# A change to a kernel

A Trainium2 kernel in raw Bass. Each change is traced through the code before it is run; then its result is given, and at the end why.

## The inputs

The reference program's inputs, by name, type and shape:

~~~text
dense_ctx: float32 [1024, 16]
ids: int32 [1024, 39]
tbl_0: float32 [1250, 16]
tbl_1: float32 [12500, 16]
tbl_2: float32 [125000, 16]
tbl_3: float32 [1000, 16]
tbl_4: float32 [125000, 16]
tbl_5: float32 [1250, 16]
tbl_6: float32 [125000, 16]
tbl_7: float32 [1250, 16]
tbl_8: float32 [125000, 16]
tbl_9: float32 [1000, 16]
tbl_10: float32 [125000, 16]
tbl_11: float32 [1250, 16]
tbl_12: float32 [125000, 16]
tbl_13: float32 [125000, 16]
tbl_14: float32 [1250, 16]
tbl_15: float32 [1250, 16]
tbl_16: float32 [125000, 16]
tbl_17: float32 [1000, 16]
tbl_18: float32 [125000, 16]
tbl_19: float32 [1000, 16]
tbl_20: float32 [12500, 16]
tbl_21: float32 [1000, 16]
tbl_22: float32 [1000, 16]
tbl_23: float32 [125000, 16]
tbl_24: float32 [1250, 16]
tbl_25: float32 [125000, 16]
tbl_26: float32 [125000, 16]
tbl_27: float32 [12500, 16]
tbl_28: float32 [1250, 16]
tbl_29: float32 [1000, 16]
tbl_30: float32 [1250, 16]
tbl_31: float32 [125000, 16]
tbl_32: float32 [125000, 16]
tbl_33: float32 [1250, 16]
tbl_34: float32 [1250, 16]
tbl_35: float32 [1000, 16]
tbl_36: float32 [12500, 16]
tbl_37: float32 [12500, 16]
tbl_38: float32 [1250, 16]
W_top1: float32 [208, 512]
b_top1: float32 [512]
W_top2: float32 [512, 256]
b_top2: float32 [256]
W_top3: float32 [256, 1]
L0_rec_W0: float32 [1521, 128]
L0_rec_W1: float32 [2496, 128]
~~~

## The kernel

This version passes the check below. Parts that the changes do not touch are left out, as marked.

~~~python
from contextlib import ExitStack
import numpy as np
import concourse.bass as bass
from concourse import mybir
ALU = mybir.AluOpType
ACT = mybir.ActivationFunctionType
AX = mybir.AxisListType
F32 = mybir.dt.float32
F32R = mybir.dt.float32r
BF16 = mybir.dt.bfloat16
I32 = mybir.dt.int32
P = 128
BATCH, FIELDS, DIM, MAPS = 1024, 39, 16, 128
NEXT = MAPS // 2
DENSE, TOP1, TOP2 = 16, 512, 256
BLOCKS = BATCH // P
QUARTERS = 4
TILES = BLOCKS * QUARTERS
DT = DIM // QUARTERS
BANK = 512
COLS = DT * P
PAIR = 2
WIDE = PAIR * COLS
PAIRS = FIELDS * (FIELDS + 1) // 2
FULL0 = PAIRS // P
REST = PAIRS - FULL0 * P
REST_AT = (0, 32, 64)
ROWS_R = REST_AT[-1] + REST
CH0 = FULL0 + 1
OWN = FULL0 - 1
PART = DIM - DT
CH1 = -(-FIELDS // 2)
FPAD = 2 * CH1
HALF = CH1 - 1
QUARTER = P // 4
SPREADS = ((QUARTER, NEXT, 0), (0, QUARTER, 1), (P - QUARTER, QUARTER, 1))
LOW_AT = 64
KR = LOW_AT + FPAD
TILE_EVENTS = "FVR0F0V0FHTVFFF"
FIRST_EVENTS = "FFR0F0F0FKTWFFF"
FIRST_TILES = 2
TOWER_AT = {1: (12, "M"), 2: (13, "N")}
AHEAD = {"F": 0, "H": 0, "K": 0, "V": 0, "W": 0, "0": 1, "R": 1, "T": 2}
LAYER0, LAYER1, SPLIT1, WHOLE, TOWER = "0R", "FHKVW", "HKVW", "0HKVW", "MNY"
HEAD_EVENTS = [("T", 0), ("R", 0), ("0", 0), ("0", 0), ("0", 0), ("T", 1)] + [("-", None)] * 3
TAIL_EVENTS = [("-", None)] * 6 + [(k, BLOCKS - 1) for k in TOWER]
RING = 4
XRING = 2
XSEL = 2
SLOTS = 2
NSPLIT = 8
NLOW = 7
NPROD = 10
FILL_LEAD = 3
MULT_LEAD = 4
ACT_LEAD = 2
ROUND_LEAD = 3
LOW0_LEAD = 0
LOW_LEAD = 1
LOWP_LEAD = 2
LAG0 = 3
LAG1 = 2
SPREAD_LEAD = 6
STORE_LAG = 3
RELU_LAG = 3
SUM_LAG = RELU_LAG + 3
DIRECT_PARTS, DIRECT_LAST = [(1, 14), (1, 15)], (2, 14)
CUR_PARTS, CUR_LAST = [(3, 6), (3, 13)], (0, 6)
FIRST_FIELDS = 20
LAY_OUT_AT = (24, 34)
GATHER_AT = (30, 54)
GATHER_END = 30
FIELD_PARTS = ((0, FIRST_FIELDS), (FIRST_FIELDS, FIELDS))
def layer_of(kind):
    return "1" if kind in LAYER1 else "0" if kind in LAYER0 else kind
def with_tower(tiles):
    found = []
    for q, events in enumerate(tiles):
        kinds = list(events)
        if q in TOWER_AT:
            at, kind = TOWER_AT[q]
            kinds.insert(at, kind)
        found.append("".join(kinds))
    return found
def block_events():
    return with_tower([TILE_EVENTS] * QUARTERS)
def first_block():
    return with_tower([FIRST_EVENTS] * FIRST_TILES + [TILE_EVENTS] * (QUARTERS - FIRST_TILES))
def plan():
    events, done = [], {}
    def add(kind, at):
        if kind in AHEAD and at >= TILES:
            return
        if kind in TOWER and at < 0:
            kind = "-"
        layer = layer_of(kind)
        if kind in "HKR":
            events.append((kind, at, FULL0 if kind == "R" else HALF - 1))
            return
        n = done.get((layer, at), 0)
        done[layer, at] = n + 1
        events.append((kind, at, PAIR * n))
    for kind, tile in HEAD_EVENTS:
        add(kind, tile)
    for t in range(TILES):
        kinds = first_block()[t] if t < QUARTERS else block_events()[t % QUARTERS]
        for kind in kinds:
            if kind == "M" and t // QUARTERS > 0:
                add("M", t // QUARTERS - 1)
            else:
                add(kind, t // QUARTERS - 1 if kind in TOWER else t + AHEAD[kind])
    for kind, b in TAIL_EVENTS:
        add(kind, b)
    return events
# ... lines 115 to 132 left out
    sel = np.zeros((KR, CH0, P), np.float32)
# ... lines 134 to 147 left out
def build(nc, ids, tables, sel_in, fold_in, w0a_in, w0b_in, w1_in, dense_in, top1_in, b1_in, top2_in, b2_in,
          top3_in, eye_in, out):
    events = plan()
    n_ev = len(events)
    head = len(HEAD_EVENTS)
    per_block = sum(map(len, block_events()))
    block_at = [head + per_block * b for b in range(BLOCKS)]
    counted = {"fills": "T" + LAYER0 + TOWER, "slots": "T" + LAYER0 + TOWER, "copies": "T", "steps0": LAYER0,
               "splits": LAYER0 + SPLIT1, "whole": WHOLE, "splits0": LAYER0, "splits1": SPLIT1, "steps1": LAYER1,
               "native": "FHK", "rounds": SPLIT1, "low_v": "0RKW", "low_p": "HV"}
    upto = {}
    for name, kinds in counted.items():
        n, upto[name] = 0, []
        for kind, _, _ in events:
# ... lines 162 to 165 left out
    split_chunks = sorted({c for kind, _, c in events if kind in "VW"})
    def through(name, e, i):
        return upto[name][e] + i * a_block[name]
    first, last, split_of = {}, {}, {}
    for e, (kind, tile, c) in enumerate(events):
        layer = layer_of(kind)
        first.setdefault((layer, tile), e)
        last[layer, tile] = e
        if kind in SPLIT1:
            split_of[tile] = e
    def opens(e):
        return first[layer_of(events[e][0]), events[e][1]] == e
    def closes(e):
        return last[layer_of(events[e][0]), events[e][1]] == e
    def prod(e):
        return (upto["steps1"][e] - 1) % NPROD
    def half(e):
        return (upto["splits"][e] - 1) % NSPLIT
    def lo(e):
        return (upto["whole"][e] - 1) % NLOW
    def slot_of(e):
        return slot[(upto["slots"][e] - 1) % SLOTS]
    def user_before(e, name, back):
        n = upto[name][e] - back
        return None if n < 1 else upto[name].index(n)
    with ExitStack() as ctx:
        def sb(name, shape, dt=F32):
            return ctx.enter_context(nc.sbuf_tensor(name, shape, dt))
        def sem(name):
            return ctx.enter_context(nc.semaphore(name))
# ... lines 196 to 198 left out
        rows_kept = sb("rows_kept", [P, DIM, FPAD])
        xrows = sb("xrows", [FPAD, XRING, COLS])
        xsel = sb("xsel", [KR, XSEL, COLS], F32R)
# ... lines 202 to 205 left out
        w0h = sb("w0h", [P, CH0, MAPS], F32R)
# ... lines 207 to 211 left out
        sel = sb("sel", [KR, CH0, P], F32R)
        fold = sb("fold", [P, CH0, FIELDS])
        eye = sb("eye", [P, P])
# ... lines 215 to 225 left out
        x_dram = nc.dram_tensor("x_dram", (RING, 2, CH1, COLS), F32, kind="Internal").ap()
# ... lines 227 to 230 left out
        psum = ctx.enter_context(nc.psum_tensor("psum", [P, 8, BANK], F32))
        slot = [psum[:, PAIR * s:PAIR * s + PAIR, :] for s in range(SLOTS)]
        acc = [psum[:, 4 + s, :] for s in range(2)]
        hid = psum[:, 6:8, :]
# ... lines 235 to 237 left out
        w1_loaded = sem("w1_loaded")
        sel_loaded = sem("sel_loaded")
        top_loaded = sem("top_loaded")
        gathered = [sem(f"gathered{n}") for n in range(2)]
        laid_out = [sem(f"laid_out{n}") for n in range(2)]
        setup_v = sem("setup_v")
        spread = [sem(f"spread{n}") for n in range(NPROD)]
        x_stored = [sem(f"x_stored{n}") for n in range(RING)]
# ... lines 246 to 248 left out
        sel_ready = sem("sel_ready")
        filled = sem("filled")
        copied = sem("copied")
        x_split = sem("x_split")
        high0_ready = sem("high0_ready")
        squared = sem("squared")
        multiplied = sem("multiplied")
# ... lines 256 to 258 left out
        split0_done = sem("split0_done")
# ... lines 260 to 274 left out
        def timeline(engine, slots_of):
            for e in range(-max(FILL_LEAD, SPREAD_LEAD), block_at[loop_from]):
                slots_of(e, 0)
            with engine.Fori(0, loop_to - loop_from) as i:
                for e in range(block_at[loop_from], block_at[loop_from + 1]):
                    slots_of(e, i)
            for e in range(block_at[loop_to], n_ev + SUM_LAG):
                slots_of(e, 0)
        def wait_low(engine, e, i):
            if events[e][0] in "HV":
                engine.wait_ge(low_p, through("low_p", e, i))
            else:
                engine.wait_ge(low_v, through("low_v", e, i))
        def wait_split(engine, e, i):
            if events[e][0] in LAYER0:
                engine.wait_ge(split0_done, through("splits0", e, i))
            else:
                engine.wait_ge(split1_done, through("splits1", e, i))
        def wait_read(engine, e, i):
            if events[e][0] == "F":
                engine.wait_ge(native_done, through("native", e, i))
            elif events[e][0] in "VW":
                wait_low(engine, e, i)
            else:
                wait_split(engine, e, i)
        def wait_halves(engine, e, i):
            was = user_before(e, "splits", NSPLIT)
            if was is not None:
                wait_split(engine, was, i)
        def kind_of(e):
            return events[e][0] if 0 <= e < n_ev else None
        def tile_slot(e):
            if e < head:
                return -1, -1, -1
            b, at = min((e - head) // per_block, BLOCKS), e - head
            at -= b * per_block
            for q, kinds in enumerate(block_events()):
                if at < len(kinds):
                    return b, q, at
                at -= len(kinds)
            return b, QUARTERS, at
# ... lines 316 to 319 left out
        def place_of(e):
            return (e - head) // per_block, (e - head) % per_block
        @block.sync
        def _(sp):
            def spread_x(e, i):
                _, tile, c = events[e]
                was = user_before(e, "steps1", NPROD)
                if was is not None:
                    wait_read(sp, was, i)
                if opens(e) and tile == 0:
                    sp.wait_ge(x_stored[0], 16)
                for at, n, h in SPREADS:
                    if at == P - QUARTER and closes(e) and tile + 1 < TILES:
                        sp.wait_ge(x_stored[(tile + 1) % RING], 16 * ((tile + 1) // RING + 1) + i * 16)
                    src = x_dram[tile % RING, h, c:c + PAIR, :]
                    sp.dma_start(products[at:at + n, prod(e), :].rearrange("p (n c) -> p n c", n=PAIR),
                                 src.partition_broadcast(n)).then_inc(spread[prod(e)], 16)
            def store_x(e, i):
                tile = events[e][1]
                sp.wait_ge(copied, through("copies", e, i))
                sp.dma_start(x_dram[tile % RING].rearrange("h n c -> (h n) c"),
                             xrows[:, tile % XRING, :]).then_inc(x_stored[tile % RING], 16)
            def load_dense(b, i):
                src = dense_in[b] if isinstance(i, int) else dense_in[bass.ds(b + i, 1)].rearrange("a d n -> (a d) n")
                sp.dma_start(feat_d[0:DENSE, :], src).then_inc(dense_loaded, 16)
            def slots_of(e, i):
                if kind_of(e - STORE_LAG) == "T":
                    store_x(e - STORE_LAG, i)
                if kind_of(e + SPREAD_LEAD) in tuple(LAYER1):
                    spread_x(e + SPREAD_LEAD, i)
                if kind_of(e - 1) == "M" and events[e - 1][1] + 1 < BLOCKS:
                    sp.wait_ge(filled, through("fills", e - 1, i))
                    load_dense(events[e - 1][1] + 1, i)
            sp.dma_start(ids_now[:], ids[0]).then_inc(ids_loaded, 16)
            sp.dma_start(stage_w0a, w0a_in).then_inc(w0_loaded, 16)
            sp.dma_start(stage_w0b, w0b_in).then_inc(w0_loaded, 16)
            sp.dma_start(fold[:], fold_in).then_inc(w0_loaded, 16)
            sp.dma_start(stage_sel, sel_in).then_inc(sel_loaded, 16)
            sp.dma_start(eye[:], eye_in).then_inc(sel_loaded, 16)
            sp.dma_start(w1[:].rearrange("p c m -> p (c m)"), w1_in).then_inc(w1_loaded, 16)
            sp.dma_start(ids_all[:], ids.rearrange("b p f -> p b f")).then_inc(all_loaded, 16)
            sp.dma_start(top1[:], top1_in).then_inc(top_loaded, 16)
            sp.dma_start(top2[:], top2_in).then_inc(top_loaded, 16)
            sp.dma_start(top3[:], top3_in).then_inc(top_loaded, 16)
            sp.dma_start(b1[:], b1_in).then_inc(top_loaded, 16)
            sp.dma_start(b2[:], b2_in).then_inc(top_loaded, 16)
            sp.wait_ge(setup_v, 1)
            load_dense(0, 0)
            timeline(sp, slots_of)
            sp.wait_ge(y_ready, BLOCKS + 1)
            sp.dma_start(out, y_row[:, P:]).then_inc(stored, 16)
            sp.wait_ge(stored, 16)
        @block.gpsimd
        def _(pool):
            def gather(f):
                pool.indirect_dma_start(rows[:, f * DIM:(f + 1) * DIM], None, tables[f],
                                        bass.IndirectOffsetOnAxis(ap=ids_now[:, f:f + 1],
                                                                  axis=0)).then_inc(gathered[f >= FIRST_FIELDS], 16)
            def low1(e, i):
                was = user_before(e, "whole", NLOW)
                if was is not None:
                    wait_split(pool, was, i)
                pool.wait_ge(rounded, through("rounds", e, i))
                pool.tensor_tensor(zl[:, lo(e), :], products[:, prod(e), :], zh[:, half(e), :].bitcast(F32),
                                   ALU.subtract).then_inc(low_p, 1)
            def low_last(e, i):
                was = user_before(e, "whole", NLOW)
                if was is not None:
                    wait_split(pool, was, i)
                pool.wait_ge(rounded, through("rounds", e, i))
                pool.tensor_tensor(zl[:, lo(e), 0:COLS], products[:, prod(e), COLS:WIDE],
                                   zh[:, half(e), 0:COLS].bitcast(F32), ALU.subtract).then_inc(low_p, 1)
            def free_slots(b, lo, hi):
                return [at for at in range(lo, hi) if kind_of(block_at[b] + at + LOWP_LEAD) not in ("H", "V")]
            def gathers_at(b, at):
                late = free_slots(1, GATHER_AT[0], per_block)
                early = free_slots(min(b, 1), 0, GATHER_END)
                before = 0 if b == 0 else len(late)
                if at in late and b + 2 < BLOCKS:
                    n, of = late.index(at), len(late) + len(free_slots(1, 0, GATHER_END))
                elif at in early and b + 1 < BLOCKS:
                    n, of = before + early.index(at), before + len(early)
                else:
                    return ()
                return range(FIELDS * n // of, FIELDS * (n + 1) // of)
            def slots_of(e, i):
                b, at = place_of(e)
                for part in range(2):
                    if e >= head and at == GATHER_AT[part] and b + 2 < BLOCKS:
                        pool.wait_ge(laid_out[part], b + 2 + i)
                if kind_of(e + LOWP_LEAD) == "H":
                    low_last(e + LOWP_LEAD, i)
                if kind_of(e + LOWP_LEAD) == "V":
                    low1(e + LOWP_LEAD, i)
                if e < head or b >= BLOCKS:
                    return
                for f in gathers_at(b, at):
                    gather(f)
            pool.wait_ge(ids_loaded, 16)
            for f in range(FIELDS):
                gather(f)
            pool.wait_ge(laid_out[0], 1)
            pool.wait_ge(laid_out[1], 1)
            timeline(pool, slots_of)
        @block.vector
        def _(dve):
            rows_df = rows[:].rearrange("p (f d) -> p d f", d=DIM)
            def lay_out(b, part, i):
                lo, hi = FIELD_PARTS[part]
                dve.wait_ge(gathered[part], 16 * (hi - lo) * (b + 1) + i * (16 * (hi - lo)))
                if b > 0:
                    dve.wait_ge(filled, through("fills", first["T", QUARTERS * b - 1], i))
                if b + 1 < BLOCKS:
                    at = (b + 1) * FIELDS + lo + i * FIELDS
                    flat = ids_all[:].rearrange("p b f -> p (b f)")
                    dve.tensor_copy(ids_now[:, lo:hi], flat[:, at:at + hi - lo] if isinstance(i, int) else
                                    flat[:, bass.ds(at, hi - lo)])
                if lo <= HALF < hi:
                    dve.tensor_copy(rows_kept[:, :, FIELDS:FPAD], rows_df[:, :, HALF:HALF + 1])
                dve.tensor_copy(rows_kept[:, :, lo:hi], rows_df[:, :, lo:hi]).then_inc(laid_out[part], 1)
            def split_x(e, i):
                tile = events[e][1]
                dve.wait_ge(copied, through("copies", e, i))
                dve.tensor_tensor(xsel[LOW_AT:KR, tile % XSEL, :], slot_of(e)[0:FPAD, 0, :],
                                  xsel[0:FPAD, tile % XSEL, :].bitcast(F32), ALU.subtract).then_inc(x_split, 1)
            def multiply(e, i):
                _, tile, _ = events[e]
                if opens(e):
                    dve.wait_ge(hid_ready, tile + 1 + i * QUARTERS)
                uses = sum(k in LAYER1 and prod(x) == prod(e) for x, (k, _, _) in enumerate(events[:e + 1]))
                dve.wait_ge(spread[prod(e)], 48 * uses + i * (48 * a_block["steps1"] // NPROD))
                to = products[:, prod(e), :].rearrange("p (a b) -> p a b", a=PAIR)
                dve.tensor_tensor(to, to, hid[:, tile % 2:tile % 2 + 1, :].to_broadcast([P, PAIR, COLS]),
                                  ALU.mult).then_inc(multiplied, 1)
            def low0(e, i):
                was = user_before(e, "whole", NLOW)
                if was is not None:
                    wait_split(dve, was, i)
                dve.wait_ge(squared, through("steps0", e, i))
                dve.tensor_tensor(zl[:, lo(e), :], slot_of(e).rearrange("p a b -> p (a b)"),
                                  zh[:, half(e), :].bitcast(F32), ALU.subtract).then_inc(low_v, 1)
# ... lines 461 to 465 left out
            def low1(e, i):
                was = user_before(e, "whole", NLOW)
                if was is not None:
                    wait_split(dve, was, i)
                dve.wait_ge(rounded, through("rounds", e, i))
                dve.tensor_tensor(zl[:, lo(e), :], products[:, prod(e), :], zh[:, half(e), :].bitcast(F32),
                                  ALU.subtract).then_inc(low_v, 1)
            def low_last(e, i):
                was = user_before(e, "whole", NLOW)
                if was is not None:
                    wait_split(dve, was, i)
                dve.wait_ge(rounded, through("rounds", e, i))
                dve.tensor_tensor(zl[:, lo(e), 0:COLS], products[:, prod(e), COLS:WIDE],
                                  zh[:, half(e), 0:COLS].bitcast(F32), ALU.subtract).then_inc(low_v, 1)
# ... lines 480 to 484 left out
            def sum_last(which, feat, lo, b, i, ready, part, feats):
                dve.wait_ge(ready, QUARTERS * (b + 1) + i * QUARTERS)
                dve.wait_ge(part, 2 * (b + 1) + i * 2)
                if b > 0:
                    dve.wait_ge(filled, through("fills", first["M", b - 1], i))
                dve.tensor_reduce(feat[lo:P, :], maps[lo:P, which, PART:].rearrange("p d b -> p b d"), AX.X,
                                  ALU.add).then_inc(feats, 1)
            def slots_of(e, i):
                b, at = place_of(e)
                if kind_of(e + LOW_LEAD) == "R":
                    low_rest(e + LOW_LEAD, i)
                if kind_of(e + LOW_LEAD) == "K":
                    low_last(e + LOW_LEAD, i)
                if kind_of(e + LOW_LEAD) == "W":
                    low1(e + LOW_LEAD, i)
                if kind_of(e + MULT_LEAD) in tuple(LAYER1):
                    multiply(e + MULT_LEAD, i)
                if kind_of(e + LOW0_LEAD) == "0":
                    low0(e + LOW0_LEAD, i)
                if kind_of(e + LOW_LEAD) == "T":
                    split_x(e + LOW_LEAD, i)
                if e >= head and at in LAY_OUT_AT and b + 1 < BLOCKS:
                    lay_out(b + 1, LAY_OUT_AT.index(at), i)
                sums(e, i)
            def sums(e, i):
                b, q, at = tile_slot(e)
                if (q, at) in DIRECT_PARTS:
                    sum_part(0, NEXT, DIRECT_PARTS.index((q, at)), b, i, direct_ready, direct_part)
                if (q, at) == DIRECT_LAST:
                    sum_last(0, feat_d, NEXT, b, i, direct_ready, direct_part, direct_feats)
                if (q, at) in CUR_PARTS:
                    sum_part(1, 0, CUR_PARTS.index((q, at)), b, i, cur_ready, cur_part)
                if (q, at) == CUR_LAST and b > 0:
                    sum_last(1, feat_c, 0, b - 1, i, cur_ready, cur_part, cur_feats)
            dve.memset(act2[:], 0.0).then_inc(top2_act, 1)
            dve.memset(xsel[:].bitcast(F32), 0.0)
            dve.memset(w1x[NEXT:P, 1, :].bitcast(F32), 0.0)
            dve.memset(feat_d[0:NEXT, :], 0.0).then_inc(setup_v, 1)
            w0h_flat = w0h[:].rearrange("p c m -> p (c m)")
            w0l_flat = w0l[:].rearrange("p c m -> p (c m)")
            rest_l = slice(REST_AT[1], REST_AT[1] + REST)
            dve.wait_ge(w0_loaded, 48)
            dve.tensor_tensor(stage_w0a, stage_w0a, stage_w0b, ALU.add).then_inc(setup_v, 1)
            dve.wait_ge(setup_v, 2)
            dve.tensor_scalar(stage_w0a, stage_w0a, 0.5, None, ALU.mult).then_inc(setup_v, 1)
            dve.wait_ge(sel_loaded, 32)
            dve.tensor_copy(sel[:].rearrange("p s m -> p (s m)"), stage_sel).then_inc(sel_ready, 1)
            dve.wait_ge(folded, 1)
            dve.tensor_copy(stage_own, acc[0][0:FIELDS, 0:MAPS]).then_inc(setup_v, 1)
            dve.wait_ge(setup_v, 4)
            dve.tensor_copy(w0h_flat, stage_w0a).then_inc(setup_v, 1)
# ... lines 536 to 538 left out
            for n, c in enumerate(split_chunks):
                dve.tensor_copy(w1h[:, n], w1[:, c:c + PAIR, :]).then_inc(setup_v, 1)
            dve.wait_ge(setup_v, 6 + len(split_chunks))
            for n, c in enumerate(split_chunks):
                dve.tensor_tensor(w1l[:, n], w1[:, c:c + PAIR, :], w1h[:, n].bitcast(F32), ALU.subtract)
            dve.tensor_tensor(w1x[NEXT:P, 0, :], w1[NEXT:P, HALF, :], w1x[NEXT:P, 0, :].bitcast(F32), ALU.subtract)
            dve.tensor_tensor(w0l_flat, stage_w0a, w0h_flat.bitcast(F32), ALU.subtract).then_inc(setup_v, 1)
            dve.wait_ge(setup_v, 7 + len(split_chunks))
            dve.tensor_copy(w0h[rest_l, FULL0, :], w0l[rest_l, FULL0, :].bitcast(F32)).then_inc(w_ready, 1)
            dve.wait_ge(all_loaded, 16)
            lay_out(0, 0, 0)
            lay_out(0, 1, 0)
            timeline(dve, slots_of)
        @block.scalar
        def _(act):
            def copy_out(e, i):
                tile = events[e][1]
                act.wait_ge(filled, through("fills", e, i))
                if tile >= XSEL:
                    act.wait_ge(filled, through("fills", last["0", tile - XSEL], i))
                act.copy(xsel[0:FPAD, tile % XSEL, :], slot_of(e)[0:FPAD, 0, :])
                if tile >= XRING:
                    n = (tile - XRING) // RING + 1
                    act.wait_ge(x_stored[(tile - XRING) % RING], 16 * n + i * 16)
                act.copy(xrows[:, tile % XRING, :], slot_of(e)[0:FPAD, 0, :]).then_inc(copied, 1)
            def square(e, i):
                act.wait_ge(filled, through("fills", e, i))
                wait_halves(act, e, i)
                r, n = (ROWS_R, 1) if events[e][0] == "R" else (P, PAIR)
                src = slot_of(e)[0:r, 0:n, :].rearrange("p a b -> p (a b)")
                act.activation(zh[0:r, half(e), 0:n * COLS], src, ACT.Square).then_inc(high0_ready, 1)
                act.activation(src, src, ACT.Square).then_inc(squared, 1)
            def round_high(e, i):
                act.wait_ge(multiplied, through("steps1", e, i))
                wait_halves(act, e, i)
                act.copy(zh[:, half(e), :], products[:, prod(e), :]).then_inc(rounded, 1)
            def round_last(e, i):
                act.wait_ge(multiplied, through("steps1", e, i))
                wait_halves(act, e, i)
                act.copy(zh[:, half(e), 0:COLS], products[:, prod(e), COLS:WIDE]).then_inc(rounded, 1)
# ... lines 579 to 598 left out
            def tower(e, i):
                kind, b, _ = events[e]
                act.wait_ge(filled, through("fills", e, i))
                if kind == "M":
                    for m in range(TOP1 // P):
                        ins = act.activation(act1[:, m, :], slot_of(e)[:, 0, m * P:(m + 1) * P], ACT.Relu,
                                             bias=b1[:, m:m + 1])
                    ins.then_inc(top1_act, 1)
                    copy_y(e, b - 1, i)
                if kind == "N":
                    for m in range(TOP2 // P):
                        ins = act.activation(act2[:, m, :], slot_of(e)[:, 0, m * P:(m + 1) * P], ACT.Relu,
                                             bias=b2[:, m:m + 1])
                    ins.then_inc(top2_act, 1)
                if kind == "Y":
                    copy_y(e, b, i)
            def slots_of(e, i):
                for tile in range(TILES):
                    if last["0", tile] + RELU_LAG == e:
                        relu0(tile, i)
                if kind_of(e + ACT_LEAD) in ("M", "N", "Y"):
                    tower(e + ACT_LEAD, i)
                if kind_of(e + ACT_LEAD) in tuple(LAYER0):
                    square(e + ACT_LEAD, i)
                if kind_of(e + ACT_LEAD) == "T":
                    copy_out(e + ACT_LEAD, i)
                if kind_of(e + ROUND_LEAD) in ("H", "K"):
                    round_last(e + ROUND_LEAD, i)
                if kind_of(e + ROUND_LEAD) in ("V", "W"):
                    round_high(e + ROUND_LEAD, i)
                for tile in range(TILES):
                    if last["1", tile] + 1 == e:
                        relu1(tile, i)
# ... lines 632 to 637 left out
        def _(pe):
# ... lines 639 to 644 left out
            def fill(e, i):
                kind, tile, c = events[e]
                was = user_before(e, "slots", SLOTS)
                if was is not None:
                    of, b = events[was][:2]
                    if of == "T":
                        pe.wait_ge(x_split, through("copies", was, i))
                    elif of in LAYER0:
                        wait_low(pe, was, i)
                    elif of == "M":
                        pe.wait_ge(y_ready, b + 1 + i)
# ... lines 656 to 658 left out
                if kind == "Y":
                    third_layer(e, tile, i).then_inc(filled, 1)
                    return
                if kind == "M":
# ... lines 663 to 666 left out
                    for m in range(TOP1 // P):
                        for q, f in enumerate((feat_c, feat_d)):
                            ins = pe.matmul(to[:, 0, m * P:(m + 1) * P], top1[:, q, m * P:(m + 1) * P], f[:],
                                            start=(q == 0), stop=(q == 1))
                    ins.then_inc(filled, 1)
                    return
                if kind == "N":
                    pe.wait_ge(top1_act, tile + 1 + i)
                    for m in range(TOP2 // P):
                        for q in range(TOP1 // P):
                            ins = pe.matmul(to[:, 0, m * P:(m + 1) * P], top2[:, q, m * P:(m + 1) * P], act1[:, q, :],
                                            start=(q == 0), stop=(q == TOP1 // P - 1))
                    ins.then_inc(filled, 1)
                    return
                if kind == "T":
                    pe.wait_ge(laid_out[0], tile // QUARTERS + 1 + i)
                    pe.wait_ge(laid_out[1], tile // QUARTERS + 1 + i)
                    flat = rows_kept[:].rearrange("p d f -> p (d f)")
                    for d in range(DT):
                        at, n = (tile % QUARTERS * DT + d) * FPAD, 2 * FPAD if d == 0 else FPAD
                        ins = pe.transpose(to[0:n, 0, d * P:(d + 1) * P], flat[:, at:at + n], eye[:])
                    ins.then_inc(filled, 1)
                    return
                if opens(e):
                    pe.wait_ge(x_split, through("copies", first["T", tile], i))
                for n in range(1 if kind == "R" else PAIR):
                    r = ROWS_R if kind == "R" else P
                    ins = pe.matmul(to[0:r, n, :], sel[:, c + n, 0:r], xsel[:, tile % XSEL, :],
                                    start=True, stop=True)
                ins.then_inc(filled, 1)
            def wait_acc(e, i):
                kind, tile, _ = events[e]
                if opens(e) and kind in LAYER0 and tile >= 2:
                    pe.wait_ge(cur_ready, tile - 1 + i * QUARTERS)
                if opens(e) and kind in LAYER1:
                    pe.wait_ge(direct_ready, tile + 1 + i * QUARTERS)
            def native(e, i):
                kind, tile, c = events[e]
                wait_acc(e, i)
                pe.wait_ge(multiplied, through("steps1", e, i))
                chunks = range(PAIR if kind == "F" else 1)
                for n in chunks:
                    ins = pe.matmul(acc[tile % 2], w1[:, c + n, :], products[:, prod(e), n * COLS:(n + 1) * COLS],
                                    start=(opens(e) and n == 0), stop=(closes(e) and n == chunks[-1]))
                ins.then_inc(native_done, 1)
            def high0(e, i):
                _, tile, c = events[e]
                pe.wait_ge(high0_ready, through("steps0", e, i))
                for n in range(PAIR):
                    for w in (w0h, w0l):
                        pe.matmul(acc[tile % 2], w[:, c + n, :], zh[:, half(e), n * COLS:(n + 1) * COLS],
                                  start=False, stop=False)
            def low0(e, i):
                _, tile, c = events[e]
                wait_low(pe, e, i)
                for n in range(PAIR):
                    ins = pe.matmul(acc[tile % 2], w0h[:, c + n, :], zl[:, lo(e), n * COLS:(n + 1) * COLS],
                                    start=False, stop=(closes(e) and n == PAIR - 1))
                ins.then_inc(split0_done, 1)
            def rest0(e, i):
                _, tile, c = events[e]
                wait_acc(e, i)
                wait_low(pe, e, i)
                pe.matmul(acc[tile % 2], w0h[0:ROWS_R, c, :], zh[0:ROWS_R, half(e), 0:COLS],
                          start=True, stop=False).then_inc(split0_done, 1)
            def last1(e, i):
                tile = events[e][1]
                wait_low(pe, e, i)
                pe.matmul(acc[tile % 2], w1x[:, 0, :], zh[:, half(e), 0:COLS], start=False, stop=False)
                pe.matmul(acc[tile % 2], w1x[:, 1, :], zl[:, lo(e), 0:COLS], start=False,
                          stop=False).then_inc(split1_done, 1)
            def high1(e, i):
                _, tile, c = events[e]
                pe.wait_ge(rounded, through("rounds", e, i))
                for n in range(PAIR):
                    for w in (w1h, w1l):
                        pe.matmul(acc[tile % 2], w[:, split_chunks.index(c), n, :],
                                  zh[:, half(e), n * COLS:(n + 1) * COLS], start=False, stop=False)
            def low1(e, i):
                _, tile, c = events[e]
                wait_low(pe, e, i)
                for n in range(PAIR):
                    ins = pe.matmul(acc[tile % 2], w1h[:, split_chunks.index(c), n, :],
                                    zl[:, lo(e), n * COLS:(n + 1) * COLS], start=False, stop=False)
                ins.then_inc(split1_done, 1)
            def slots_of(e, i):
                if kind_of(e - LAG0) == "0":
                    low0(e - LAG0, i)
                if kind_of(e) == "R":
                    rest0(e, i)
                if kind_of(e - LAG1) in ("H", "K"):
                    last1(e - LAG1, i)
                if kind_of(e - LAG1) in ("V", "W"):
                    low1(e - LAG1, i)
                if kind_of(e) in ("F", "H", "K"):
                    native(e, i)
                if kind_of(e) == "0":
                    high0(e, i)
                if kind_of(e) in ("V", "W"):
                    high1(e, i)
                if kind_of(e + FILL_LEAD) in tuple("T" + LAYER0 + TOWER):
                    fill(e + FILL_LEAD, i)
            pe.wait_ge(setup_v, 3)
            for c in range(CH0):
                ins = pe.matmul(acc[0][0:FIELDS, 0:MAPS], fold[:, c, :], stage_w0a[:, c * MAPS:(c + 1) * MAPS],
                                start=(c == 0), stop=(c == CH0 - 1))
            ins.then_inc(folded, 1)
            pe.wait_ge(sel_ready, 1)
            pe.wait_ge(w_ready, 1)
            pe.wait_ge(top_loaded, 5 * 16)
            timeline(pe, slots_of)
def kernel(**inputs):
# ... lines 779 to 782 left out
    def given(name, a):
        a = np.ascontiguousarray(a)
        arrays[name] = a
        return nc.dram_tensor(name, a.shape, mybir.dt.from_np(a.dtype), kind="ExternalInput").ap()
    def rows_of(w, index):
        w = np.concatenate([w, np.zeros((1, w.shape[1]), w.dtype)])
        return w[index].reshape(index.shape[0], -1)
# ... lines 790 to 801 left out
    args = [
# ... lines 803 to 816 left out
        nc.dram_tensor("y_dram", (1, BATCH), F32, kind="ExternalOutput").ap(),
# ... lines 818 to 822 left out
~~~

## The check

Each version is built for the chip and then run in the instruction-level simulator with its race detector on. The run must end, and the outputs must be finite and agree with the reference within bounds. A version can fail by a data race, a semaphore race, a deadlock, NaN or inf, wrong values, a read of memory that it has not written, or a refusal by the build. The simulator fills memory that was never written with NaN and refuses most reads of bytes that still belong to an earlier tile.

## Change 1, to the kernel above

~~~diff
--- before.py
+++ after.py
@@ -37,12 +37,14 @@
 LOW_AT = 64
 KR = LOW_AT + FPAD
 TILE_EVENTS = "FVR0F0V0FHTVFFF"
-FIRST_EVENTS = "FFR0F0F0FKTWFFF"
-FIRST_TILES = 2
+FIRST_EVENTS = ("FFR0F-F-FKTWFFF", "FFR0F0F0FKTWFFF")
 TOWER_AT = {1: (12, "M"), 2: (13, "N")}
 AHEAD = {"F": 0, "H": 0, "K": 0, "V": 0, "W": 0, "0": 1, "R": 1, "T": 2}
+TRANSPOSED = "TPQ"
 LAYER0, LAYER1, SPLIT1, WHOLE, TOWER = "0R", "FHKVW", "HKVW", "0HKVW", "MNY"
-HEAD_EVENTS = [("T", 0), ("R", 0), ("0", 0), ("0", 0), ("0", 0), ("T", 1)] + [("-", None)] * 3
+HEAD_EVENTS = [("Q", 0), ("0", 0), ("P", 1), ("0", 1)] + [("-", None)] * 5 + [
+    ("P", 0), ("0", 0), ("P", 1), ("0", 1)] + [("-", None)] * 5 + [
+    ("T", 0), ("R", 0), ("0", 0), ("T", 1)] + [("-", None)] * 3
 TAIL_EVENTS = [("-", None)] * 6 + [(k, BLOCKS - 1) for k in TOWER]
 RING = 4
 XRING = 2
@@ -66,13 +68,14 @@
 SUM_LAG = RELU_LAG + 3
 DIRECT_PARTS, DIRECT_LAST = [(1, 14), (1, 15)], (2, 14)
 CUR_PARTS, CUR_LAST = [(3, 6), (3, 13)], (0, 6)
-FIRST_FIELDS = 20
-LAY_OUT_AT = (24, 34)
-GATHER_AT = (30, 54)
+FIELD_PARTS = ((0, 24), (24, 33), (33, FIELDS))
+LAY_OUT_AT = {27: (0,), 33: (1, 2)}
+HEAD_LAY_OUT_AT = {5: (1,), 14: (2,)}
+GATHER_AT = {30: 0, 54: 2}
 GATHER_END = 30
-FIELD_PARTS = ((0, FIRST_FIELDS), (FIRST_FIELDS, FIELDS))
+AWAKE_AT = {5: 10, 14: 6}
 def layer_of(kind):
-    return "1" if kind in LAYER1 else "0" if kind in LAYER0 else kind
+    return "1" if kind in LAYER1 else "0" if kind in LAYER0 else "P" if kind == "Q" else kind
 def with_tower(tiles):
     found = []
     for q, events in enumerate(tiles):
@@ -85,7 +88,7 @@
 def block_events():
     return with_tower([TILE_EVENTS] * QUARTERS)
 def first_block():
-    return with_tower([FIRST_EVENTS] * FIRST_TILES + [TILE_EVENTS] * (QUARTERS - FIRST_TILES))
+    return with_tower([*FIRST_EVENTS] + [TILE_EVENTS] * (QUARTERS - len(FIRST_EVENTS)))
 def plan():
     events, done = [], {}
     def add(kind, at):
@@ -108,7 +111,7 @@
             if kind == "M" and t // QUARTERS > 0:
                 add("M", t // QUARTERS - 1)
             else:
-                add(kind, t // QUARTERS - 1 if kind in TOWER else t + AHEAD[kind])
+                add(kind, t // QUARTERS - 1 if kind in TOWER else t + AHEAD.get(kind, 0))
     for kind, b in TAIL_EVENTS:
         add(kind, b)
     return events
@@ -152,7 +155,8 @@
     head = len(HEAD_EVENTS)
     per_block = sum(map(len, block_events()))
     block_at = [head + per_block * b for b in range(BLOCKS)]
-    counted = {"fills": "T" + LAYER0 + TOWER, "slots": "T" + LAYER0 + TOWER, "copies": "T", "steps0": LAYER0,
+    counted = {"fills": TRANSPOSED + LAYER0 + TOWER, "slots": TRANSPOSED + LAYER0 + TOWER, "copies": "TQ",
+               "selected": TRANSPOSED, "steps0": LAYER0,
                "splits": LAYER0 + SPLIT1, "whole": WHOLE, "splits0": LAYER0, "splits1": SPLIT1, "steps1": LAYER1,
                "native": "FHK", "rounds": SPLIT1, "low_v": "0RKW", "low_p": "HV"}
     upto = {}
@@ -166,13 +170,18 @@
     split_chunks = sorted({c for kind, _, c in events if kind in "VW"})
     def through(name, e, i):
         return upto[name][e] + i * a_block[name]
-    first, last, split_of = {}, {}, {}
+    first, last, split_of, rows_of, read_by = {}, {}, {}, {}, {}
     for e, (kind, tile, c) in enumerate(events):
         layer = layer_of(kind)
         first.setdefault((layer, tile), e)
         last[layer, tile] = e
         if kind in SPLIT1:
             split_of[tile] = e
+        if kind in TRANSPOSED:
+            rows_of[tile] = e
+        if kind in LAYER0:
+            rows_of[e, tile] = rows_of[tile]
+            read_by[rows_of[tile]] = e
     def opens(e):
         return first[layer_of(events[e][0]), events[e][1]] == e
     def closes(e):
@@ -183,6 +192,10 @@
         return (upto["splits"][e] - 1) % NSPLIT
     def lo(e):
         return (upto["whole"][e] - 1) % NLOW
+    def xbuf(e):
+        return (upto["selected"][e] - 1) % XSEL
+    def stores(tile):
+        return 16 * (tile // RING + 1 + (tile % RING == 0))
     def slot_of(e):
         return slot[(upto["slots"][e] - 1) % SLOTS]
     def user_before(e, name, back):
@@ -238,8 +251,8 @@
         w1_loaded = sem("w1_loaded")
         sel_loaded = sem("sel_loaded")
         top_loaded = sem("top_loaded")
-        gathered = [sem(f"gathered{n}") for n in range(2)]
-        laid_out = [sem(f"laid_out{n}") for n in range(2)]
+        gathered = [sem(f"gathered{n}") for n in range(len(FIELD_PARTS))]
+        laid_out = [sem(f"laid_out{n}") for n in range(len(FIELD_PARTS))]
         setup_v = sem("setup_v")
         spread = [sem(f"spread{n}") for n in range(NPROD)]
         x_stored = [sem(f"x_stored{n}") for n in range(RING)]
@@ -249,6 +262,7 @@
         sel_ready = sem("sel_ready")
         filled = sem("filled")
         copied = sem("copied")
+        x_ready = sem("x_ready")
         x_split = sem("x_split")
         high0_ready = sem("high0_ready")
         squared = sem("squared")
@@ -301,6 +315,8 @@
             was = user_before(e, "splits", NSPLIT)
             if was is not None:
                 wait_split(engine, was, i)
+        def part_of(f):
+            return next(n for n, (lo, hi) in enumerate(FIELD_PARTS) if lo <= f < hi)
         def kind_of(e):
             return events[e][0] if 0 <= e < n_ev else None
         def tile_slot(e):
@@ -328,22 +344,26 @@
                     wait_read(sp, was, i)
                 if opens(e) and tile == 0:
                     sp.wait_ge(x_stored[0], 16)
+                if c == 2 * PAIR and tile == 0:
+                    sp.wait_ge(x_stored[0], stores(0))
                 for at, n, h in SPREADS:
                     if at == P - QUARTER and closes(e) and tile + 1 < TILES:
-                        sp.wait_ge(x_stored[(tile + 1) % RING], 16 * ((tile + 1) // RING + 1) + i * 16)
+                        sp.wait_ge(x_stored[(tile + 1) % RING], stores(tile + 1) + i * 16)
                     src = x_dram[tile % RING, h, c:c + PAIR, :]
                     sp.dma_start(products[at:at + n, prod(e), :].rearrange("p (n c) -> p n c", n=PAIR),
                                  src.partition_broadcast(n)).then_inc(spread[prod(e)], 16)
             def store_x(e, i):
-                tile = events[e][1]
+                kind, tile, _ = events[e]
                 sp.wait_ge(copied, through("copies", e, i))
-                sp.dma_start(x_dram[tile % RING].rearrange("h n c -> (h n) c"),
-                             xrows[:, tile % XRING, :]).then_inc(x_stored[tile % RING], 16)
+                early = FIELD_PARTS[0][1]
+                lo, hi = (0, early) if kind == "Q" else (early if tile == 0 else 0, FPAD)
+                sp.dma_start(x_dram[tile % RING].rearrange("h n c -> (h n) c")[lo:hi],
+                             xrows[lo:hi, tile % XRING, :]).then_inc(x_stored[tile % RING], 16)
             def load_dense(b, i):
                 src = dense_in[b] if isinstance(i, int) else dense_in[bass.ds(b + i, 1)].rearrange("a d n -> (a d) n")
                 sp.dma_start(feat_d[0:DENSE, :], src).then_inc(dense_loaded, 16)
             def slots_of(e, i):
-                if kind_of(e - STORE_LAG) == "T":
+                if kind_of(e - STORE_LAG) in ("T", "Q"):
                     store_x(e - STORE_LAG, i)
                 if kind_of(e + SPREAD_LEAD) in tuple(LAYER1):
                     spread_x(e + SPREAD_LEAD, i)
@@ -374,7 +394,7 @@
             def gather(f):
                 pool.indirect_dma_start(rows[:, f * DIM:(f + 1) * DIM], None, tables[f],
                                         bass.IndirectOffsetOnAxis(ap=ids_now[:, f:f + 1],
-                                                                  axis=0)).then_inc(gathered[f >= FIRST_FIELDS], 16)
+                                                                  axis=0)).then_inc(gathered[part_of(f)], 16)
             def low1(e, i):
                 was = user_before(e, "whole", NLOW)
                 if was is not None:
@@ -392,7 +412,7 @@
             def free_slots(b, lo, hi):
                 return [at for at in range(lo, hi) if kind_of(block_at[b] + at + LOWP_LEAD) not in ("H", "V")]
             def gathers_at(b, at):
-                late = free_slots(1, GATHER_AT[0], per_block)
+                late = free_slots(1, min(GATHER_AT), per_block)
                 early = free_slots(min(b, 1), 0, GATHER_END)
                 before = 0 if b == 0 else len(late)
                 if at in late and b + 2 < BLOCKS:
@@ -404,9 +424,8 @@
                 return range(FIELDS * n // of, FIELDS * (n + 1) // of)
             def slots_of(e, i):
                 b, at = place_of(e)
-                for part in range(2):
-                    if e >= head and at == GATHER_AT[part] and b + 2 < BLOCKS:
-                        pool.wait_ge(laid_out[part], b + 2 + i)
+                if e >= head and at in GATHER_AT and b + 2 < BLOCKS:
+                    pool.wait_ge(laid_out[GATHER_AT[at]], b + 2 + i)
                 if kind_of(e + LOWP_LEAD) == "H":
                     low_last(e + LOWP_LEAD, i)
                 if kind_of(e + LOWP_LEAD) == "V":
@@ -414,19 +433,22 @@
                 if e < head or b >= BLOCKS:
                     return
                 for f in gathers_at(b, at):
+                    if b == 0 and f == FIELD_PARTS[1][0] and at < min(GATHER_AT):
+                        pool.wait_ge(laid_out[2], 1)
                     gather(f)
             pool.wait_ge(ids_loaded, 16)
             for f in range(FIELDS):
                 gather(f)
             pool.wait_ge(laid_out[0], 1)
-            pool.wait_ge(laid_out[1], 1)
             timeline(pool, slots_of)
         @block.vector
         def _(dve):
             rows_df = rows[:].rearrange("p (f d) -> p d f", d=DIM)
-            def lay_out(b, part, i):
-                lo, hi = FIELD_PARTS[part]
-                dve.wait_ge(gathered[part], 16 * (hi - lo) * (b + 1) + i * (16 * (hi - lo)))
+            def lay_out(b, parts, i):
+                lo, hi = FIELD_PARTS[parts[0]][0], FIELD_PARTS[parts[-1]][1]
+                for part in parts:
+                    n = 16 * (FIELD_PARTS[part][1] - FIELD_PARTS[part][0])
+                    dve.wait_ge(gathered[part], n * (b + 1) + i * n)
                 if b > 0:
                     dve.wait_ge(filled, through("fills", first["T", QUARTERS * b - 1], i))
                 if b + 1 < BLOCKS:
@@ -436,12 +458,14 @@
                                     flat[:, bass.ds(at, hi - lo)])
                 if lo <= HALF < hi:
                     dve.tensor_copy(rows_kept[:, :, FIELDS:FPAD], rows_df[:, :, HALF:HALF + 1])
-                dve.tensor_copy(rows_kept[:, :, lo:hi], rows_df[:, :, lo:hi]).then_inc(laid_out[part], 1)
+                dve.tensor_copy(rows_kept[:, :, lo:hi], rows_df[:, :, lo:hi]).then_inc(laid_out[parts[-1]], 1)
             def split_x(e, i):
-                tile = events[e][1]
-                dve.wait_ge(copied, through("copies", e, i))
-                dve.tensor_tensor(xsel[LOW_AT:KR, tile % XSEL, :], slot_of(e)[0:FPAD, 0, :],
-                                  xsel[0:FPAD, tile % XSEL, :].bitcast(F32), ALU.subtract).then_inc(x_split, 1)
+                if events[e][0] == "T" and events[e][1] > 0:
+                    dve.wait_ge(copied, through("copies", e, i))
+                else:
+                    dve.wait_ge(x_ready, through("selected", e, i))
+                dve.tensor_tensor(xsel[LOW_AT:KR, xbuf(e), :], slot_of(e)[0:FPAD, 0, :],
+                                  xsel[0:FPAD, xbuf(e), :].bitcast(F32), ALU.subtract).then_inc(x_split, 1)
             def multiply(e, i):
                 _, tile, _ = events[e]
                 if opens(e):
@@ -501,10 +525,12 @@
                     multiply(e + MULT_LEAD, i)
                 if kind_of(e + LOW0_LEAD) == "0":
                     low0(e + LOW0_LEAD, i)
-                if kind_of(e + LOW_LEAD) == "T":
+                if kind_of(e + LOW_LEAD) in tuple(TRANSPOSED):
                     split_x(e + LOW_LEAD, i)
                 if e >= head and at in LAY_OUT_AT and b + 1 < BLOCKS:
-                    lay_out(b + 1, LAY_OUT_AT.index(at), i)
+                    lay_out(b + 1, LAY_OUT_AT[at], i)
+                if e in HEAD_LAY_OUT_AT:
+                    lay_out(0, HEAD_LAY_OUT_AT[e], i)
                 sums(e, i)
             def sums(e, i):
                 b, q, at = tile_slot(e)
@@ -518,6 +544,7 @@
                     sum_last(1, feat_c, 0, b - 1, i, cur_ready, cur_part, cur_feats)
             dve.memset(act2[:], 0.0).then_inc(top2_act, 1)
             dve.memset(xsel[:].bitcast(F32), 0.0)
+            dve.memset(rows_kept[:], 0.0)
             dve.memset(w1x[NEXT:P, 1, :].bitcast(F32), 0.0)
             dve.memset(feat_d[0:NEXT, :], 0.0).then_inc(setup_v, 1)
             w0h_flat = w0h[:].rearrange("p c m -> p (c m)")
@@ -546,20 +573,25 @@
             dve.wait_ge(setup_v, 7 + len(split_chunks))
             dve.tensor_copy(w0h[rest_l, FULL0, :], w0l[rest_l, FULL0, :].bitcast(F32)).then_inc(w_ready, 1)
             dve.wait_ge(all_loaded, 16)
-            lay_out(0, 0, 0)
-            lay_out(0, 1, 0)
+            lay_out(0, (0,), 0)
             timeline(dve, slots_of)
         @block.scalar
         def _(act):
             def copy_out(e, i):
-                tile = events[e][1]
+                kind, tile, _ = events[e]
                 act.wait_ge(filled, through("fills", e, i))
-                if tile >= XSEL:
-                    act.wait_ge(filled, through("fills", last["0", tile - XSEL], i))
-                act.copy(xsel[0:FPAD, tile % XSEL, :], slot_of(e)[0:FPAD, 0, :])
+                was = user_before(e, "selected", XSEL)
+                if was is not None:
+                    act.wait_ge(filled, through("fills", read_by[was], i))
+                act.copy(xsel[0:FPAD, xbuf(e), :], slot_of(e)[0:FPAD, 0, :]).then_inc(x_ready, 1)
+                if kind == "P":
+                    return
+                if tile == 0:
+                    act.wait_ge(x_split, through("selected", e, i))
+                if kind == "T" and tile == 0:
+                    act.wait_ge(x_stored[0], 16)
                 if tile >= XRING:
-                    n = (tile - XRING) // RING + 1
-                    act.wait_ge(x_stored[(tile - XRING) % RING], 16 * n + i * 16)
+                    act.wait_ge(x_stored[(tile - XRING) % RING], stores(tile - XRING) + i * 16)
                 act.copy(xrows[:, tile % XRING, :], slot_of(e)[0:FPAD, 0, :]).then_inc(copied, 1)
             def square(e, i):
                 act.wait_ge(filled, through("fills", e, i))
@@ -620,7 +652,7 @@
                     tower(e + ACT_LEAD, i)
                 if kind_of(e + ACT_LEAD) in tuple(LAYER0):
                     square(e + ACT_LEAD, i)
-                if kind_of(e + ACT_LEAD) == "T":
+                if kind_of(e + ACT_LEAD) in tuple(TRANSPOSED):
                     copy_out(e + ACT_LEAD, i)
                 if kind_of(e + ROUND_LEAD) in ("H", "K"):
                     round_last(e + ROUND_LEAD, i)
@@ -647,8 +679,10 @@
                 was = user_before(e, "slots", SLOTS)
                 if was is not None:
                     of, b = events[was][:2]
-                    if of == "T":
-                        pe.wait_ge(x_split, through("copies", was, i))
+                    if of in TRANSPOSED:
+                        pe.wait_ge(x_split, through("selected", was, i))
+                        if of != "P":
+                            pe.wait_ge(copied, through("copies", was, i))
                     elif of in LAYER0:
                         wait_low(pe, was, i)
                     elif of == "M":
@@ -678,22 +712,28 @@
                                             start=(q == 0), stop=(q == TOP1 // P - 1))
                     ins.then_inc(filled, 1)
                     return
-                if kind == "T":
-                    pe.wait_ge(laid_out[0], tile // QUARTERS + 1 + i)
-                    pe.wait_ge(laid_out[1], tile // QUARTERS + 1 + i)
+                if kind in TRANSPOSED:
+                    if kind == "T":
+                        pe.wait_ge(laid_out[0], tile // QUARTERS + 1 + i)
+                        pe.wait_ge(laid_out[2], tile // QUARTERS + 1 + i)
+                    else:
+                        pe.wait_ge(laid_out[c // PAIR], 1)
                     flat = rows_kept[:].rearrange("p d f -> p (d f)")
                     for d in range(DT):
                         at, n = (tile % QUARTERS * DT + d) * FPAD, 2 * FPAD if d == 0 else FPAD
                         ins = pe.transpose(to[0:n, 0, d * P:(d + 1) * P], flat[:, at:at + n], eye[:])
                     ins.then_inc(filled, 1)
                     return
-                if opens(e):
-                    pe.wait_ge(x_split, through("copies", first["T", tile], i))
+                if rows_of[e, tile] not in [rows_of.get((x, tile)) for x in range(e)]:
+                    pe.wait_ge(x_split, through("selected", rows_of[e, tile], i))
                 for n in range(1 if kind == "R" else PAIR):
                     r = ROWS_R if kind == "R" else P
-                    ins = pe.matmul(to[0:r, n, :], sel[:, c + n, 0:r], xsel[:, tile % XSEL, :],
+                    ins = pe.matmul(to[0:r, n, :], sel[:, c + n, 0:r], xsel[:, xbuf(rows_of[e, tile]), :],
                                     start=True, stop=True)
                 ins.then_inc(filled, 1)
+            def stay_awake(times):
+                for _ in range(times):
+                    pe.matmul(hid[:, 0, 0:P], eye[:], eye[:], start=True, stop=True)
             def wait_acc(e, i):
                 kind, tile, _ = events[e]
                 if opens(e) and kind in LAYER0 and tile >= 2:
@@ -715,7 +755,7 @@
                 for n in range(PAIR):
                     for w in (w0h, w0l):
                         pe.matmul(acc[tile % 2], w[:, c + n, :], zh[:, half(e), n * COLS:(n + 1) * COLS],
-                                  start=False, stop=False)
+                                  start=(opens(e) and n == 0 and w is w0h), stop=False)
             def low0(e, i):
                 _, tile, c = events[e]
                 wait_low(pe, e, i)
@@ -728,7 +768,7 @@
                 wait_acc(e, i)
                 wait_low(pe, e, i)
                 pe.matmul(acc[tile % 2], w0h[0:ROWS_R, c, :], zh[0:ROWS_R, half(e), 0:COLS],
-                          start=True, stop=False).then_inc(split0_done, 1)
+                          start=opens(e), stop=False).then_inc(split0_done, 1)
             def last1(e, i):
                 tile = events[e][1]
                 wait_low(pe, e, i)
@@ -764,7 +804,9 @@
                     high0(e, i)
                 if kind_of(e) in ("V", "W"):
                     high1(e, i)
-                if kind_of(e + FILL_LEAD) in tuple("T" + LAYER0 + TOWER):
+                if e in AWAKE_AT:
+                    stay_awake(AWAKE_AT[e])
+                if kind_of(e + FILL_LEAD) in tuple(TRANSPOSED + LAYER0 + TOWER):
                     fill(e + FILL_LEAD, i)
             pe.wait_ge(setup_v, 3)
             for c in range(CH0):
~~~

### Trace

1. The diff, hunk by hunk.
- Constants: FIRST_EVENTS becomes two strings, the first with two "-". HEAD_EVENTS grows from 9 to 25 entries with new kinds P and Q. FIELD_PARTS has three parts, and LAY_OUT_AT, HEAD_LAY_OUT_AT, GATHER_AT and AWAKE_AT are new or reshaped.
- `layer_of`, `first_block`, `plan`: Q maps to layer P, and `AHEAD.get(kind, 0)` serves "-".
- Counters: `selected` is added, "copies" counts TQ, and fills and slots count TPQ.
- `rows_of`, `read_by`, `xbuf`, `stores`: indices for xsel and for x_stored.
- Semaphores: gathered and laid_out go from 2 to 3 each, and x_ready is new.
- Sync: the x_dram[0] store is split in rows, with new x_stored counts.
- Pool: gather waits. Vector: `lay_out` over parts, `split_x`, a memset of rows_kept. Scalar: `copy_out`.
- Tensor: `fill`, `stay_awake` into hid (bank 6), start flags in `high0` and `rest0`.

2. Events by number. Head: Q0 at 0, "0" of tile 0 at 1, P1 at 2, "0" of tile 1 at 3, P0 at 9, "0" at 10, P1 at 11, "0" at 12, T0 at 18, R0 at 19, "0" at 20, T1 at 21, so head=25. Then F at 25 and 26, R of tile 1 at 27, "0" at 28, K at 34, T2 at 35. Tile 0 gets chunks 0, 2, 4 from events 1, 10, 20. Tile 1 gets 0, 2, 4 from 3, 12, 28. Both get R with chunk 6. Every layer-0 chunk appears once.

3. Does the first "0" see all fields it needs? Event 1 uses chunks 0 and 1 (256 rows) with fields 0..23 present. Pairs of distinct fields ordered by the larger number give 24*23/2=276, and 33*32/2=528 covers 512. These are the smallest such counts, and 741 distinct pairs plus 39 own squares make 780, with the last 12 in REST. The selection order is in `pair_at` and `selections`, left out. The counts fit that order, but no printed line proves it.

4. Unwritten columns of rows_kept: early transposes read 40 or 80 columns, of which 24..38 are not yet gathered. `dve.memset(rows_kept[:], 0.0)` precedes the setup waits, and field column 39 is copied by part 0 because HALF=19 lies in (0, 24). No NaN meets a zero weight.

5. Does `lay_out(0, (1,), 0)` overwrite columns that a transpose still reads, since b == 0 skips the `filled` wait? DVE runs it at slot 5. Transposes Q0 and P1 are events 0 and 2. DVE's `split_x(2)` at slot 1 waits x_ready>=2, and ACT raised that after `filled` covered event 2. Part 2 is laid out at slot 14, after `split_x(11)` at slot 10. Both writes are ordered.

6. Do PE and DVE wait in a circle there? `fill(9)` at PE slot 6 waits laid_out[1]>=1 from DVE slot 5. DVE through slot 5 needs split_x(0), low0(1), low0(3) and split_x(2), fed by ACT copies at slots -2 and 0, by ACT squares at slots -1 and 1 and by fills at PE slots -3 to 0. `fill(18)` at PE slot 15 needs laid_out[2] from DVE slot 14. No cycle forms.

7. PSUM slot of a transpose. The Trainium skill's PSUM page counts ACT and DVE reads of one bank and quadrant together as a collision. For P, ACT copies xsel and returns, and DVE waits x_ready. For Q0 and T0, ACT copies xsel, DVE subtracts, and ACT waits `x_split` before `xrows`. For later T, DVE waits `copied`, which follows both ACT reads. The reuse in `fill` waits x_split, and copied when the kind is not P. All readers are covered.

8. xsel buffers: selected runs Q0:0, P1:1, P0:0, P1:1, T0:0, T1:1, T2:0. `copy_out(9)` waits fills through read_by[0]=1, T0 through read_by[9]=10, T2 (35) through read_by[18]=20, T3 through read_by[21]=28. A steady block selects four tiles, so parity holds in the loop. `rows_of[e, tile]` makes events 1, 3, 10, 12, 19 and 27 wait x_split. Events 20 and 28 reuse an earlier wait on the same engine.

9. x_dram and x_stored. Q stores rows 0..23 (count 16), and T0 stores rows 24..39 (count 32). Spreads of tile 0 at c=0 read rows 0,1,20,21, and c=2 reads 2,3,22,23. Both lie under the wait for 16. c=4 is event 29, whose spread at SP slot 23 waits stores(0)=32, and T0's store is issued at slot 21. K reads 18,19,38,39 later still.
The reuse of xrows[:, 0] by T0 waits x_stored[0]>=16, and no second store can be in flight then, since T0's store itself needs T0's `copied`. T4 brings 48, and stores(4)=16*(1+1+1)=48. T2 waits stores(0)=32. Loop trips add 16 per block. The counts agree.

10. Accumulation flags. Tile 0 opens at event 1, so `high0(1)` starts with n=0, w0h. The write covers the 512-column bank on 128 partitions. `rest0(19)` has start=False. Low0(20) at slot 23 is the stop. Tile 1 opens at event 3 in the other bank. From tile 2 the R event opens, and high0 never starts. Two groups are open at once, but in banks 4 and 5. The skipped `wait_acc` only applies for tile >= 2.

11. Counter order: PE raises split0_done at slots 4, 6, 13, 15, 19, 23, 27, 31 for events 1, 3, 10, 12, 19, 20, 27, 28, so event order holds. low_v runs slots 1, 3, 10, 12, 18, 20, 26, 28. Eight splits and six whole entries precede K, as many as the old sequence had, so the zh and zl rings keep their phase. Four extra transposes keep the parity of the two PSUM slots.

12. multiply(25) on DVE slot 21 waits hid_ready from ACT slot 23 (relu0 internals left out). ACT slots 19 to 23 hold T1's copy, then nothing before relu0. PE low0(20) at 23 needs DVE slot 20. This closes.

13. `stay_awake` writes hid bank 6 at PE slots 5 and 14. eye arrived through sel_loaded 32, sel_ready. The first ACT write to hid is relu0(0), placed after event 20, and the printed placement puts its PE result behind both bursts in program order. The skill states that matmuls complete in program order. Operands are 128x128 fp32 SBUF into PSUM: legal.

14. Gathers. Pool waits laid_out[0]>=1 first, and in block 0 waits laid_out[2]>=1 at f=24, which DVE signals after part 1 too. In steady blocks there are 23 late and 23 early free slots. Before slot 54 fields reach 39*18//46=15, and through slot 61 they reach 19, all below 24 and covered by laid_out[0]. Fields 24 and up come in the next block, after the wait on laid_out[2] at 54. lay_out at 27 waits gathered[0], and part (1,2) at 33 waits gathered[1] and gathered[2] in full. Pool's slot 29 needs rounding of event at 31, multiplied at DVE slot 27 before its lay_out. T4's fill at 38 follows 33. No cycle.

15. Weighing. The riskiest access is the write of rows_kept parts 1 and 2 between early transposes, closed by `dve.wait_ge(x_ready, through("selected", e, i))`. The remaining doubt is the unseen pair order, which would give wrong values if it did not run by the larger field. The forecast is a pass.

Verdict before the run: it passes the check (chance of passing: 82 in 100).

### Result

The version passed the check. It also gave the right result on a Trainium2 chip.

## Why change 1 passed

A near version failed with a data race:

~~~text
PsumBankConflict: PSUM bank conflict (core 0): DVE READ(psum) and the earlier Activation READ(psum) both use PSUM bank 0, partitions 0-31, and nothing orders them: the earlier instruction is Activation instruction #3 and engine DVE is only synchronized with Activation instructions through #2.
Prior Instruction I-2382 : ACT TensorCopy out=[dt.float32@xrows_set:[[1024, 40], [1, 512]]] in=[dt.float32@psum_set:[[4096, 40], [1, 512]]]  update:S[copied]++1
[cut]
~~~

From that version to this one:

~~~diff
--- before.py
+++ after.py
@@ -74,5 +74,5 @@
 GATHER_AT = {30: 0, 54: 2}
 GATHER_END = 30
-AWAKE_AT = {5: (14, 4), 14: (6, 0)}
+AWAKE_AT = {5: 10, 14: 6}
 def layer_of(kind):
     return "1" if kind in LAYER1 else "0" if kind in LAYER0 else "P" if kind == "Q" else kind
@@ -461,5 +461,8 @@
                 dve.tensor_copy(rows_kept[:, :, lo:hi], rows_df[:, :, lo:hi]).then_inc(laid_out[parts[-1]], 1)
             def split_x(e, i):
-                dve.wait_ge(x_ready, through("selected", e, i))
+                if events[e][0] == "T" and events[e][1] > 0:
+                    dve.wait_ge(copied, through("copies", e, i))
+                else:
+                    dve.wait_ge(x_ready, through("selected", e, i))
                 dve.tensor_tensor(xsel[LOW_AT:KR, xbuf(e), :], slot_of(e)[0:FPAD, 0, :],
                                   xsel[0:FPAD, xbuf(e), :].bitcast(F32), ALU.subtract).then_inc(x_split, 1)
@@ -584,4 +587,6 @@
                 if kind == "P":
                     return
+                if tile == 0:
+                    act.wait_ge(x_split, through("selected", e, i))
                 if kind == "T" and tile == 0:
                     act.wait_ge(x_stored[0], 16)
@@ -727,7 +732,5 @@
                                     start=True, stop=True)
                 ins.then_inc(filled, 1)
-            def stay_awake(times, fields):
-                if fields:
-                    pe.wait_ge(gathered[1], 16 * fields)
+            def stay_awake(times):
                 for _ in range(times):
                     pe.matmul(hid[:, 0, 0:P], eye[:], eye[:], start=True, stop=True)
@@ -803,5 +806,5 @@
                     high1(e, i)
                 if e in AWAKE_AT:
-                    stay_awake(*AWAKE_AT[e])
+                    stay_awake(AWAKE_AT[e])
                 if kind_of(e + FILL_LEAD) in tuple(TRANSPOSED + LAYER0 + TOWER):
                     fill(e + FILL_LEAD, i)
~~~

The tightest place is the PSUM bank of a fresh transpose, which has three readers: the ACT copy into `xsel`, the ACT copy into `xrows`, and the DVE subtraction in `split_x`. The message states the rule: a DVE read and an ACT read of one bank, on the same partitions, must be ordered. The Trainium skill's PSUM page agrees that reads against reads collide.

The near version's `split_x` waited only `dve.wait_ge(x_ready, through("selected", e, i))`. That semaphore rises after the first ACT copy, so nothing ordered the DVE read with the second. The message prints that copy, I-2382, with `out` in `xrows_set` and `update:S[copied]++1`, and says DVE is synchronized only through Activation instruction #2. The DVE instruction is cut off; likely it is `split_x` of event Q0, whose slot begins at bank 0.

This version separates the pair in two ways. For Q0 and T0, DVE goes first and ACT holds the second copy behind `act.wait_ge(x_split, through("selected", e, i))`. For later T events, DVE waits `copied`, which follows both ACT reads. Kind P returns before the `xrows` copy, so `x_ready` is enough there. Reuse of the slot waits `x_split` and, unless the kind is P, `copied`.

The trace in hindsight. The forecast was right, and step 7 decided it: it took every reader of a transposed slot and named the waits that the near version lacked. Step 15 called a `rows_kept` write the riskiest access instead; the near break was in step 7's PSUM reads.

Step 14 is false at "Pool's slot 29 needs rounding of event at 31". Position 31 of a block is the "F" that opens its third tile, so slot 29 has no subtraction. In a steady block the last one before slot 30 is at slot 24, for the V at 26, multiplied at DVE slot 22. The conclusion stands.

Step 3 rested on the left-out `pair_at` and `selections`; the correct result settles that doubt. Steps 12 and 13 rested partly on the left-out `relu0`.

To carry over. When a change lets a second engine start on a PSUM tile after the first of two reads by another engine, check that a wait orders it with the later read too, because two reads of one bank and quadrant collide.
